# Attention edge loop: pooled PSUM banks for the two counting chains, and Vector operands for destination ids, attention weights and exponentials read from PSUM

A Trainium2 kernel in raw Bass, reviewed for correctness before it was run.

## The reference

~~~python
import numpy as np
import jax
import jax.numpy as jnp
def _softmax(x, axis=-1):
    return jax.nn.softmax(x, axis=axis)
def _gelu(x):
    return jax.nn.gelu(x, approximate=True)
def _silu(x):
    return jax.nn.silu(x)
def _sigmoid(x):
    return jax.nn.sigmoid(x)
def _layernorm(x, axis=-1, eps=1e-05):
    m = jnp.mean(x, axis=axis, keepdims=True)
    v = jnp.var(x, axis=axis, keepdims=True)
    return (x - m) / jnp.sqrt(v + eps)
def _scatter_add(tgt, idx, src, axis=0):
    return tgt.at[idx].add(src)
def _segment_sum(src, seg, n):
    return jax.ops.segment_sum(src, seg, n)
kernel_name = 'mk_gnn_preln_d4_gnn_r8_3beef2'
def setup_inputs(seed: int=0):
    np.random.seed(seed)
    _w = jnp.asarray
    def _rec_inputs():
        import jax
        import jax.numpy as jnp
        _gk = jax.random.key(seed)
        x = -0.0005121 + 1.001 * jax.random.normal(jax.random.fold_in(_gk, 1), (6250, 64), jnp.float32)
        src = jax.random.randint(jax.random.fold_in(_gk, 2), (200000,), 0, 6250, jnp.int32)
        dst = jax.random.randint(jax.random.fold_in(_gk, 3), (200000,), 0, 6250, jnp.int32)
        _o = jnp.argsort(dst, stable=True)
        src = src[_o]
        dst = dst[_o]
        edge_attr_16 = 0.000254156 + 0.999948 * jax.random.normal(jax.random.fold_in(_gk, 11), (200000, 16), jnp.float32)
        edge_attr_64 = -6.74381e-05 + 0.999835 * jax.random.normal(jax.random.fold_in(_gk, 12), (200000, 64), jnp.float32)
        return (x, src, dst, edge_attr_16, edge_attr_64)
    x, src, dst, edge_attr_16, edge_attr_64 = _rec_inputs()
    def _L0_gnn_setup():
        import jax, jax.numpy as jnp
        import numpy as np
        N, E = (6250, 100000)
        NODE_DIM, EDGE_DIM, HEADS = (64, 16, 4)
        C = NODE_DIM // HEADS
        NEG_SLOPE = 0.2
        BN_EPS = 1e-05
        key = jax.random.key(seed)
        ks = jax.random.split(key, 12)
        glorot = lambda k, shape: jax.random.normal(k, shape, jnp.float32) * np.sqrt(2.0 / (shape[0] + shape[-1]))
        return {'x': jax.random.normal(ks[0], (N, NODE_DIM), jnp.float32), 'edge_index': jax.random.randint(ks[1], (2, E), 0, N, jnp.int32), 'edge_attr': jax.random.normal(ks[2], (E, EDGE_DIM), jnp.float32), 'W_l': glorot(ks[3], (NODE_DIM, HEADS * C)), 'b_l': jnp.zeros((HEADS * C,), jnp.float32), 'W_r': glorot(ks[4], (NODE_DIM, HEADS * C)), 'b_r': jnp.zeros((HEADS * C,), jnp.float32), 'W_e': glorot(ks[5], (EDGE_DIM, HEADS * C)), 'att': glorot(ks[6], (HEADS, C)), 'bias': jnp.zeros((HEADS * C,), jnp.float32), 'gamma': jnp.ones((NODE_DIM,), jnp.float32), 'beta': jnp.zeros((NODE_DIM,), jnp.float32)}
    _L0_gnn_all = _L0_gnn_setup()
    _L0_gnn_in = {k: v for k, v in _L0_gnn_all.items() if k in ('W_l', 'b_l', 'W_r', 'b_r', 'W_e', 'att', 'bias', 'gamma', 'beta')}
    del _L0_gnn_all
    def _L1_gnn_setup():
        import jax, jax.numpy as jnp
        import numpy as np
        N_NODES = 12500
        N_EDGES = 200000
        IN_DIM = 64
        OUT_DIM = 64
        T_STEPS = 4
        W_SCALE = 0.01
        key = jax.random.key(seed)
        k0, k1, k2, k3, k4, k5 = jax.random.split(key, 6)
        Xv = jax.random.normal(k0, (N_NODES, IN_DIM), dtype=jnp.float32)
        edge_index = jax.random.randint(k1, (2, N_EDGES), 0, N_NODES, dtype=jnp.int64)
        W1 = jax.random.normal(k2, (OUT_DIM, IN_DIM), dtype=jnp.float32) * W_SCALE
        W2 = jax.random.normal(k3, (OUT_DIM, OUT_DIM), dtype=jnp.float32) * W_SCALE
        W3 = jax.random.normal(k4, (OUT_DIM, OUT_DIM), dtype=jnp.float32) * W_SCALE
        W4 = jax.random.normal(k5, (OUT_DIM, 1), dtype=jnp.float32) * W_SCALE
        return {'Xv': Xv, 'edge_index': edge_index, 'W1': W1, 'W2': W2, 'W3': W3, 'W4': W4}
    _L1_gnn_all = _L1_gnn_setup()
    _L1_gnn_in = {k: v for k, v in _L1_gnn_all.items() if k in ('W1', 'W2', 'W3', 'W4')}
    del _L1_gnn_all
    def _L2_gnn_setup():
        import jax, jax.numpy as jnp
        import numpy as np
        N_NODES = 6250
        N_EDGES = 156250
        D_NODE = 64
        D_EDGE = 64
        M_OUT = 64
        U_OUT = 64
        key = jax.random.key(seed)
        k1, k2, k3, k4, k5, k6 = jax.random.split(key, 6)
        H = jax.random.normal(k1, (N_NODES, D_NODE), dtype=jnp.float32)
        Xe = jax.random.normal(k2, (N_EDGES, D_EDGE), dtype=jnp.float32)
        id_Xe = jax.random.randint(k3, (2, N_EDGES), 0, N_NODES, dtype=jnp.int64)
        M_W = jax.random.normal(k4, (M_OUT, D_NODE + D_EDGE), dtype=jnp.float32) * 0.05
        M_b = jnp.zeros((M_OUT,), dtype=jnp.float32)
        U_W = jax.random.normal(k5, (U_OUT, D_NODE + M_OUT), dtype=jnp.float32) * 0.05
        U_b = jnp.zeros((U_OUT,), dtype=jnp.float32)
        return {'H': H, 'Xe': Xe, 'id_Xe': id_Xe, 'M_W': M_W, 'M_b': M_b, 'U_W': U_W, 'U_b': U_b}
    _L2_gnn_all = _L2_gnn_setup()
    _L2_gnn_in = {k: v for k, v in _L2_gnn_all.items() if k in ('M_W', 'M_b', 'U_W', 'U_b')}
    del _L2_gnn_all
    def _L3_gnn_setup():
        import jax, jax.numpy as jnp
        import numpy as np
        N_NODES = 12500
        N_EDGES = 200000
        D_IN = 64
        D_OUT = 64
        K_HOPS = 2
        key = jax.random.key(seed)
        k1, k2, k3, k4 = jax.random.split(key, 4)
        x = jax.random.normal(k1, (N_NODES, D_IN), dtype=jnp.float32)
        W = jax.random.normal(k2, (D_OUT, D_IN), dtype=jnp.float32) * (1.0 / np.sqrt(D_IN))
        b = jax.random.normal(k3, (D_OUT,), dtype=jnp.float32) * 0.01
        edge_index = jax.random.randint(k4, (2, N_EDGES), 0, N_NODES, dtype=jnp.int64)
        return {'x': x, 'W': W, 'b': b, 'edge_index': edge_index}
    _L3_gnn_all = _L3_gnn_setup()
    _L3_gnn_in = {k: v for k, v in _L3_gnn_all.items() if k in ('W', 'b')}
    del _L3_gnn_all
    return {'x': x, 'src': src, 'dst': dst, 'edge_attr_16': edge_attr_16, 'edge_attr_64': edge_attr_64, 'L0_gnn_W_l': _L0_gnn_in['W_l'], 'L0_gnn_b_l': _L0_gnn_in['b_l'], 'L0_gnn_W_r': _L0_gnn_in['W_r'], 'L0_gnn_b_r': _L0_gnn_in['b_r'], 'L0_gnn_W_e': _L0_gnn_in['W_e'], 'L0_gnn_att': _L0_gnn_in['att'], 'L0_gnn_bias': _L0_gnn_in['bias'], 'L0_gnn_gamma': _L0_gnn_in['gamma'], 'L0_gnn_beta': _L0_gnn_in['beta'], 'L1_gnn_W1': _L1_gnn_in['W1'], 'L1_gnn_W2': _L1_gnn_in['W2'], 'L1_gnn_W3': _L1_gnn_in['W3'], 'L1_gnn_W4': _L1_gnn_in['W4'], 'L2_gnn_M_W': _L2_gnn_in['M_W'], 'L2_gnn_M_b': _L2_gnn_in['M_b'], 'L2_gnn_U_W': _L2_gnn_in['U_W'], 'L2_gnn_U_b': _L2_gnn_in['U_b'], 'L3_gnn_W': _L3_gnn_in['W'], 'L3_gnn_b': _L3_gnn_in['b']}
def reference(x, src, dst, edge_attr_16, edge_attr_64, L0_gnn_W_l, L0_gnn_b_l, L0_gnn_W_r, L0_gnn_b_r, L0_gnn_W_e, L0_gnn_att, L0_gnn_bias, L0_gnn_gamma, L0_gnn_beta, L1_gnn_W1, L1_gnn_W2, L1_gnn_W3, L1_gnn_W4, L2_gnn_M_W, L2_gnn_M_b, L2_gnn_U_W, L2_gnn_U_b, L3_gnn_W, L3_gnn_b):
    import jax
    import jax.numpy as jnp
    def _L0_gnn_ref(x, edge_index, edge_attr, W_l, b_l, W_r, b_r, W_e, att, bias, gamma, beta):
        import jax, jax.numpy as jnp
        import numpy as np
        N, E = (6250, 100000)
        NODE_DIM, EDGE_DIM, HEADS = (64, 16, 4)
        C = NODE_DIM // HEADS
        NEG_SLOPE = 0.2
        BN_EPS = 1e-05
        src, dst = (edge_index[0], edge_index[1])
        n = x.shape[0]
        xl = (x @ W_l + b_l).reshape(n, HEADS, C)
        xr = (x @ W_r + b_r).reshape(n, HEADS, C)
        e = (edge_attr @ W_e).reshape(-1, HEADS, C)
        g = jax.nn.leaky_relu(xl[src] + xr[dst] + e, NEG_SLOPE)
        logits = jnp.einsum('ehc,hc->eh', g, att)
        amax = jax.ops.segment_max(logits, dst, num_segments=n)
        ex = jnp.exp(logits - amax[dst])
        denom = jax.ops.segment_sum(ex, dst, num_segments=n)
        alpha = ex / (denom[dst] + 1e-16)
        msg = xl[src] * alpha[..., None]
        out = jax.ops.segment_sum(msg, dst, num_segments=n).reshape(n, HEADS * C) + bias
        mean = out.mean(axis=0)
        var = out.var(axis=0)
        out = (out - mean) * jax.lax.rsqrt(var + BN_EPS) * gamma + beta
        return jax.nn.gelu(out + x, approximate=False)
    def _L1_gnn_ref(Xv, edge_index, W1, W2, W3, W4):
        import jax, jax.numpy as jnp
        import numpy as np
        N_NODES = 12500
        N_EDGES = 200000
        IN_DIM = 64
        OUT_DIM = 64
        T_STEPS = 4
        W_SCALE = 0.01
        n = Xv.shape[0]
        row = edge_index[0]
        col = edge_index[1]
        deg = jax.ops.segment_sum(jnp.ones(row.shape, Xv.dtype), row, num_segments=n)
        w4 = W4[:, 0]
        v3 = deg[:, None] * jax.nn.relu(w4)[None, :] @ W3.T
        base = Xv @ W1.T + v3
        emb = jnp.zeros((n, W1.shape[0]), Xv.dtype)
        for _ in range(T_STEPS):
            neigh = jax.ops.segment_sum(emb[col], row, num_segments=n)
            emb = jax.nn.relu(base + neigh @ W2.T)
        return emb
    def _L2_gnn_ref(H, Xe, id_Xe, M_W, M_b, U_W, U_b):
        import jax, jax.numpy as jnp
        import numpy as np
        N_NODES = 6250
        N_EDGES = 156250
        D_NODE = 64
        D_EDGE = 64
        M_OUT = 64
        U_OUT = 64
        features = H[id_Xe[0]]
        M_in = jnp.concatenate([features, Xe], axis=1)
        Y = jax.nn.relu(M_in @ M_W.T + M_b)
        Z = jax.ops.segment_sum(Y, id_Xe[1], num_segments=H.shape[0])
        U_in = jnp.concatenate([H, Z], axis=1)
        H_next = jax.nn.relu(U_in @ U_W.T + U_b)
        return H_next
    def _L3_gnn_ref(x, W, b, edge_index):
        import jax, jax.numpy as jnp
        import numpy as np
        N_NODES = 12500
        N_EDGES = 200000
        D_IN = 64
        D_OUT = 64
        K_HOPS = 2
        n = x.shape[0]
        self_loops = jnp.arange(n, dtype=edge_index.dtype)
        row = jnp.concatenate([edge_index[0], self_loops])
        col = jnp.concatenate([edge_index[1], self_loops])
        ones = jnp.ones(row.shape[0], dtype=x.dtype)
        deg = jax.ops.segment_sum(ones, col, num_segments=n)
        deg_inv_sqrt = jnp.where(deg > 0, jax.lax.rsqrt(deg), 0.0).astype(x.dtype)
        norm = deg_inv_sqrt[row] * deg_inv_sqrt[col]
        h = x
        for _ in range(K_HOPS):
            h = jax.ops.segment_sum(norm[:, None] * h[row], col, num_segments=n)
        out = h @ W.T + b
        return jax.nn.relu(out)
    edge_index = jnp.stack([src, dst])
    h = jnp.maximum(_layernorm(x, axis=-1), 0.0)
    x = x + _L0_gnn_ref(h, edge_index, edge_attr_16, L0_gnn_W_l, L0_gnn_b_l, L0_gnn_W_r, L0_gnn_b_r, L0_gnn_W_e, L0_gnn_att, L0_gnn_bias, L0_gnn_gamma, L0_gnn_beta)
    h = jnp.maximum(_layernorm(x, axis=-1), 0.0)
    x = x + _L1_gnn_ref(h, edge_index, L1_gnn_W1, L1_gnn_W2, L1_gnn_W3, L1_gnn_W4)
    h = jnp.maximum(_layernorm(x, axis=-1), 0.0)
    x = x + _L2_gnn_ref(h, edge_attr_64, edge_index, L2_gnn_M_W, L2_gnn_M_b, L2_gnn_U_W, L2_gnn_U_b)
    h = jnp.maximum(_layernorm(x, axis=-1), 0.0)
    x = x + _L3_gnn_ref(h, L3_gnn_W, L3_gnn_b, edge_index)
    return x
_drawn_inputs = setup_inputs
def setup_inputs(seed=0):
    import zlib
    import numpy as np
    out = dict(_drawn_inputs(seed))
    spreads = {'L0_gnn_b_l': (0.0, 0.8),
     'L0_gnn_b_r': (0.0, 0.8),
     'L0_gnn_bias': (0.0, 2.0),
     'L0_gnn_gamma': (1.0, 0.2),
     'L0_gnn_beta': (0.0, 0.1),
     'L2_gnn_M_b': (0.0, 0.1),
     'L2_gnn_U_b': (0.0, 0.287)}
    factors = {'L1_gnn_W4': 3.681, 'L3_gnn_b': 31.124}
    for name, (base, spread) in spreads.items():
        noise = np.random.default_rng([zlib.crc32(name.encode()), seed]).standard_normal(out[name].shape)
        drawn = base * np.exp(spread * noise) if base else spread * noise
        out[name] = jnp.asarray(drawn.astype(out[name].dtype))
    for name, factor in factors.items():
        out[name] = (out[name] * factor).astype(out[name].dtype)
    return out
~~~

## The kernel before

This version passed the check below.

Parts that the change does not touch are left out, as marked.

~~~python
from contextlib import ExitStack
import concourse.bass as bass
from concourse import mybir
F32 = mybir.dt.float32
BF16 = mybir.dt.bfloat16
I32 = mybir.dt.int32
F16 = mybir.dt.float16
ALU = mybir.AluOpType
ACT = mybir.ActivationFunctionType
AX_X = mybir.AxisListType.X
P = 128
D = 64
N = 6250
NT = (N + P - 1) // P
NP = NT * P
E = 200000
HEADS, C = 4, 16
G = 8
NCH = 1568
EP = NCH * P
NG = NCH // G
PAD = NP - 1
WIN = 8
HI = P // WIN
LO = NP // HI
NW = NP // WIN
ITEMS = NCH + NW - 1
IT = (ITEMS + P - 1) // P
CH = 2
CI = 1176
CJ = 6
CB = 7
SLOTS = (6, 6, 6, 4, 6, 6, 4, 4)
CR = 7
NI = CH * CI
BIG = 3.0e38
GB, GQ = 28, 7
NQ = GB // GQ
NBT = NCH // GB
W0 = D + HEADS + 1
APART = 2.0 ** 100
ZW = 1056
ZB = 14
ZR = (EP + NP) * D // (P * ZW * ZB)
BN_EPS = 1e-5
OUTSIDE = 1.0e6
CP, CQ = 112, NCH // 112
ROUND = 1.5 * 2.0 ** 23
PT7 = 7
PIECE = NT // PT7
# ... lines 51 to 66 left out
class Stage:
# ... lines 68 to 79 left out
    def sb(self, name, shape, dt=F32):
        return self.ctx.enter_context(self.nc.sbuf_tensor(f"{self.name}_{name}", shape, dt))
    def ps(self, name, shape, dt=F32):
        return self.ctx.enter_context(self.nc.psum_tensor(f"{self.name}_{name}", shape, dt))
    def sem(self, name):
        self.sems.append(self.ctx.enter_context(self.nc.semaphore(f"{self.name}_{name}")))
        return self.sems[-1]
    def gather_sem(self, g, name):
        return g.top.ctx.enter_context(self.nc.semaphore(f"{self.name}_{name}"))
# ... lines 89 to 162 left out
def node_table(nc, g, name, src, w, width, bias_row, outs, norm=True, after=None, beside=None):
    with Stage(nc, name) as st:
# ... lines 165 to 181 left out
        PT = 4
        PW = 512 // width
        tg = [range(a, min(a + PT, NT)) for a in range(0, NT, PT)]
        wg = [range(a, min(a + PW, NT)) for a in range(0, NT, PW)]
        with st.block() as block:
# ... lines 187 to 192 left out
            def _(sp):
                sp.dma_start(ws[0:D, :], w).then_inc(s_w, 16)
                if bias_row is not None:
                    sp.dma_start(ws[D:D + 1, :], bias_row).then_inc(s_w, 16)
                sp.wait_ge(s_w, 16 if bias_row is None else 32)
                sp.wait_ge(s_mc, len(wg))
                for k, o in enumerate(outs):
# ... lines 200 to 202 left out
            def _(pe):
# ... lines 204 to 209 left out
                K = D if bias_row is None else D + 1
                pe.wait_ge(s_w, 16 if bias_row is None else 32)
                pe.wait_ge(s_one, 1)
                pe.wait_ge(s_tc, len(tg))
# ... lines 214 to 247 left out
class Degrees:
    J, R, HALF = 28, 2, NCH // 2
    def __init__(self, nc, g, st, part):
        self.nc, self.g, self.part = nc, g, part
        J, R = self.J, self.R
# ... lines 253 to 289 left out
    def sums(self, pe):
        J, R = self.J, self.R
# ... lines 292 to 422 left out
def expand_rows(nc, g, st, res):
    TB = NCH // 14
# ... lines 425 to 463 left out
                nc.gpsimd.indirect_dma_start(out=g.xe, in_=res[:, t, D:2 * D], in_offset=None,
                                             out_offset=bass.IndirectOffsetOnAxis(ap=sc_row[:, t:t + 1], axis=0))\
                    .then_inc(s_sc, 16)
            pool.wait_ge(s_tg, 16 * 14)
            pool.wait_ge(s_sc, 16 * NT)
def turns(eng, n, turn):
    turn(0)
    with eng.Fori(1, n - 1) as i:
        turn(i)
    turn(n - 1)
def edge_loop(nc, g):
    R, GH = 2, GB * HEADS
    at0 = [sum(SLOTS[:t]) for t in range(len(SLOTS) + 1)]
    PLACE = {6: range(6), 4: (0, 1, 3, 4)}
    SL = R * NQ
    TURNS = NBT // R
    LAST = NBT - 1
    with Stage(nc, "att") as st:
        dst = st.sb("dst", [P, NCH])
        we = st.sb("we", [GQ * 16, GQ * D])
        att = st.sb("att", [P, D])
        c_row2 = st.sb("c_row2", [P, P, 2], F16)
        c_lo2 = st.sb("c_lo2", [P, LO, 2], F16)
        acc = [[st.sb(f"acc{c}_{b}", [P, LO], BF16) for b in range(CR)] for c in range(CH)]
        msg = st.sb("msg", [P, GB, W0])
        with Stage(nc, "attc") as sc:
            dst_i = sc.sb("dst_i", [P, NCH], I32)
            c_lo_i = sc.sb("c_lo_i", [P, LO], I32)
            s_c, s_k, s_one, s_io = (sc.sem(k) for k in ("c", "k", "one", "io"))
            with sc.block() as block:
                @block.sync
                def _(sp):
                    sp.dma_start(dst_i[:, :], g.d["dst_cols"]).then_inc(s_c, 16)
                    sp.dma_start(att[:, :], g.d["L0_att"].partition_broadcast(P)).then_inc(s_c, 16)
                    sp.wait_ge(s_one, 1)
                    for j in range(GQ):
# ... lines 500 to 503 left out
                def _(pool):
                    nc.gpsimd.iota(c_lo_i[:, :], [[1, LO]], base=0, channel_multiplier=0).then_inc(s_io, 1)
                @block.vector
                def _(dve):
                    nc.vector.memset(we[:, :], 0.0).then_inc(s_one, 1)
                    nc.vector.memset(msg[:, :, :], 1.0).then_inc(s_one, 1)
                    for c in range(CH):
                        nc.vector.memset(acc[c][CR - 1][:, :], 0.0).then_inc(s_one, 1)
                    dve.wait_ge(s_io, 1)
                    for k in range(2):
                        nc.vector.tensor_copy(c_lo2[:, :, k], c_lo_i[:, :]).then_inc(s_one, 1)
                        nc.vector.tensor_copy(c_row2[:, :, k], g.count[:, :]).then_inc(s_one, 1)
                    dve.wait_ge(s_k, 1)
                    nc.vector.tensor_copy(dst[:, :], dst_i[:, :]).then_inc(s_one, 1)
        ix = [st.sb(f"ix{s}", [P, GB], I32) for s in range(R)]
        ends = st.sb("ends", [GH, P + 2], I32)
        dall = [st.sb(f"dall{k}", [P, GQ, P], I32) for k in range(NQ)]
        ea = [st.sb(f"ea{k}", [GQ * 16, P]) for k in range(NQ)]
        xe = [st.sb(f"xe{k}", [P, GQ, D]) for k in range(NQ)]
        S = [st.sb(f"S{s}", [P, GB, P]) for s in range(R)]
        gl = [st.sb(f"gl{s}", [P, GB, D]) for s in range(R)]
        t1 = st.sb("t1", [P, GQ, D])
        t2 = st.sb("t2", [P, GQ, D])
        L = [st.sb(f"L{s}", [P, HEADS, GB]) for s in range(R)]
        apart = st.sb("apart", [GH, P + 1])
        fw = st.sb("fw", [GH, P])
        top_ = st.sb("top", [GH, P])
        ex = st.sb("ex", [GH, P])
        xb = st.sb("xb", [P, 2 * GH])
        o = [st.sb(f"o{s}", [P, GB, W0 + HEADS]) for s in range(R)]
        ohv = [[st.sb(f"ohv{c}_{h}", [P, CJ, P, 2], BF16) for h in range(2)] for c in range(CH)]
        ohl = [[st.sb(f"ohl{c}_{h}", [P, CJ // 2, LO, 2], BF16) for h in range(2)] for c in range(CH)]
        pl = [st.ps(f"pl{k}", [P, 512]) for k in range(2)]
        pt = st.ps("pt", [P, 512])
        pm = st.ps("pm", [P, 512])
        pc = [[st.ps(f"pc{c}_{b}", [P, 512]) for b in range(2)] for c in range(CH)]
        LT = pt[0:GH, 0:P]
        exb = xb[:, 0:GH].rearrange("p (h c) -> p c h", h=HEADS)
        topb = xb[:, GH:2 * GH].rearrange("p (h c) -> p c h", h=HEADS)
        s_step, s_go = st.sem("step"), st.sem("go")
        s_S, s_pl, s_t1, s_L, s_LT, s_sub, s_exp, s_back, s_xb, s_exm, s_msg, s_sum, s_ev, s_top = (st.sem(k) for k in (
            "S", "pl", "t1", "L", "LT", "sub", "exp", "back", "xb", "exm", "msg", "sum", "ev", "top"))
        s_ends = st.sem("ends")
        s_out = [st.sem(f"out{s}") for s in range(R)]
        s_ix = [st.sem(f"ix{s}") for s in range(R)]
        s_dall = [st.sem(f"dall{k}") for k in range(NQ)]
        s_ea, s_xe = ([st.sem(f"{k}{q}") for q in range(NQ)] for k in ("ea", "xe"))
        s_gl = [[st.gather_sem(g, f"gl{s}{k}") for k in range(NQ)] for s in range(R)]
        s_oh, s_mm, s_acc = ([st.sem(f"{k}{c}") for c in range(CH)] for k in ("oh", "mm", "acc"))
        s_st = [[st.sem(f"st{c}_{b}") for b in range(CR)] for c in range(CH)]
        def known(n, under):
            return isinstance(n, int) and n < under
        with st.block() as block:
            @block.sync
            def _(sp):
                def turn(i):
                    for m in range(CB * CJ):
                        for c in range(CH):
                            row = sp.value_load(g.flush[0:1, bass.ds(i * (CB * CJ) + (c * CI + m), 1)])
                            sp.wait_ge(s_acc[c], i * (CB * CJ) + (m + 1))
                            sp.dma_start(g.A[bass.ds(row, P), :], acc[c][m % CR][:, :],
                                         bounds_check="skip_entire_dma").then_inc(s_st[c][m % CR], 16)
                turns(sp, TURNS, turn)
                for c in range(CH):
                    for b in range(CR):
                        sp.wait_ge(s_st[c][b], 16 * (CI // CR))
            @block.gpsimd
            def _(pool):
                def turn(i):
                    for s in range(R):
                        pool.wait_ge(s_ix[s], i * 16 + 16)
                        for k in range(NQ):
                            if not known(i, 1):
                                pool.wait_ge(s_msg, i * SL + (s * NQ + k + 1 - SL))
                            pool.sem_inc(s_go, 1)
                            for j in range(GQ):
                                c = k * GQ + j
                                nc.gpsimd.indirect_dma_start(
                                    out=gl[s][:, c, :], out_offset=None, in_=g.tab_l,
                                    in_offset=bass.IndirectOffsetOnAxis(ap=ix[s][:, c:c + 1], axis=0))\
                                    .then_inc(s_gl[s][k], 16)
                turns(pool, TURNS, turn)
            @block.tensor
            def _(pe):
                def item(i, t, c, m):
                    n = i * (CB * CJ) + (at0[t] + m)
                    h = t % 2
                    if m == 0:
                        pe.wait_ge(s_oh[c], i * (2 * SL) + (2 * t + 2))
                    if not known(n, 2):
                        pe.wait_ge(s_acc[c], n + (-1))
                    nc.tensor.matmul(pc[c][m % 2][:, 0:LO], ohv[c][h][:, m, :, 0], ohl[c][h][:, m // 2, :, m % 2],
                                     start=True, stop=False)
                    wait_reuse(pe, s_acc[c], n)
                    nc.tensor.matmul(pc[c][m % 2][:, 0:LO], ohv[c][h][:, m, :, 1], acc[c][(at0[t] + m - 1) % CR][:, :],
                                     start=False, stop=True).then_inc(s_mm[c], 1)
                def attributes(i, t):
                    k = t % NQ
                    n = i * SL + t
                    if not known(n, 2):
                        pe.wait_ge(s_t1, n - 1)
                    pe.wait_ge(s_ea[k], i * (16 * R) + (16 * (t // NQ) + 16))
                    nc.tensor.matmul(pl[k % 2][:, 0:GQ * D], ea[k][:, :], we[:, :], start=True, stop=False,
                                     skip_group_check=True)
                    pe.wait_ge(s_S, n + 1)
                    pe.wait_ge(s_xe[k], i * (16 * R) + (16 * (t // NQ) + 16))
                def expand(t, j):
                    k = t % NQ
                    mm = nc.tensor.matmul(pl[k % 2][:, j * D:(j + 1) * D], S[t // NQ][:, k * GQ + j, :], xe[k][:, j, :],
                                          start=False, stop=j == GQ - 1, skip_group_check=True)
                    if j == GQ - 1:
                        mm.then_inc(s_pl, 1)
                def scores(b, s):
                    wait_reuse(pe, s_xb, b)
                    pe.wait_ge(s_L, b + 1)
                    nc.tensor.transpose(LT, L[s][:, :, :].rearrange("p h c -> p (h c)"), g.ident[:, :]).then_inc(s_LT, 1)
                def back(b):
                    pe.wait_ge(s_exp, b + 1)
                    nc.tensor.transpose(pt[:, P:P + GH], ex[:, :], g.ident[0:GH, 0:GH])
                    nc.tensor.transpose(pt[:, P + GH:P + 2 * GH], top_[:, :], g.ident[0:GH, 0:GH]).then_inc(s_back, 1)
                def sums(b, s, q, js):
                    n = b * NQ + q
                    if js[0] == 0:
                        wait_reuse(pe, s_ev, n)
                        pe.wait_ge(s_exm, b + 1)
                        pe.wait_ge(s_msg, n + 1)
                    for j in js:
                        mm = nc.tensor.matmul(pm[:, j * W0:(j + 1) * W0], S[s][:, q * GQ + j, :],
# ... lines 632 to 634 left out
                def turn(i):
                    for t in range(SL):
                        s, k = divmod(t, NQ)
                        b = i * R + s
                        first, second = not known(b, 1), not known(b, 2)
                        place = PLACE[SLOTS[t]]
                        for m in range(CJ):
                            if m in place:
                                for c in range(CH):
                                    item(i, t, c, place.index(m))
                            if m == 0:
# ... lines 646 to 653 left out
                            if k == 3 and first and m in (0, 1, 3, 4):
                                sums(b - 1, 1 - s, m // 3, range(0, 4) if m % 3 == 0 else range(4, GQ))
                            if k < 2 and second and m in (0, 1):
                                sums(b - 2, s, 2 + k, range(0, 4) if m == 0 else range(4, GQ))
                turns(pe, TURNS, turn)
                for q in (2, 3):
                    sums(LAST - 1, (LAST - 1) % R, q, range(GQ))
                scores(LAST, LAST % R)
                back(LAST)
                for q in range(NQ):
                    sums(LAST, LAST % R, q, range(GQ))
            @block.vector
            def _(dve):
                v = nc.vector
                def same(i, t):
                    s, k = divmod(t, NQ)
                    n = i * SL + t
                    if not known(n, SL):
                        dve.wait_ge(s_sum, n + (1 - SL))
                    dve.wait_ge(s_dall[k], i * (16 * R) + (16 * s + 16))
                    v.tensor_tensor(S[s][:, k * GQ:(k + 1) * GQ, :], dall[k][:, :, :],
                                    spread(dst[:, bass.ds(i * (R * GB) + t * GQ, GQ)].unsqueeze(2), [P, GQ, P]),
                                    ALU.is_equal).then_inc(s_S, 1)
                def items(i, t, c):
                    h, w = t % 2, SLOTS[t]
                    n0 = i * (CB * CJ) + (c * CI + at0[t])
                    if not known(i, 1) or t >= 2:
                        dve.wait_ge(s_mm[c], i * (CB * CJ) + (at0[t - 1] if t >= 2 else (-SLOTS[SL - 1], 0)[t]))
                    v.tensor_tensor(ohv[c][h][:, 0:w, :, :], spread(c_row2[:, :, :].unsqueeze(1), [P, w, P, 2]),
                                    spread(g.vals[:, bass.ds(n0, w), :].unsqueeze(2), [P, w, P, 2]), ALU.is_equal)\
                        .then_inc(s_oh[c], 1)
                    v.tensor_tensor(ohl[c][h][:, 0:w // 2, :, :], spread(c_lo2[:, :, :].unsqueeze(1), [P, w // 2, LO, 2]),
                                    spread(g.lo[:, bass.ds(n0, w)].rearrange("p (j two) -> p j two", two=2).unsqueeze(2),
                                           [P, w // 2, LO, 2]), ALU.is_equal).then_inc(s_oh[c], 1)
                def logits(i, n, b, s, k):
                    step = InOrder(dve, s_step, n * 3 + (b * 4 + 4))
                    dve.wait_ge(s_pl, n + 1)
                    dve.wait_ge(s_gl[s][k], i * (16 * GQ) + 16 * GQ)
                    v.tensor_tensor(t1[:, :, :], pl[k % 2][:, 0:GQ * D].rearrange("p (c d) -> p c d", d=D),
                                    gl[s][:, k * GQ:(k + 1) * GQ, :], ALU.add).then_inc(s_t1, 1)
                    dve.wait_ge(s_t1, n + 1)
                    step(v.scalar_tensor_tensor(out=t2[:, :, :], in0=t1[:, :, :], scalar=0.2, in1=t1[:, :, :],
                                                op0=ALU.mult, op1=ALU.max))
                    step(v.tensor_tensor(t2[:, :, :], t2[:, :, :], spread(att[:, :].unsqueeze(1), [P, GQ, D]),
                                         ALU.mult))
                    step(v.tensor_reduce(L[s][:, :, k * GQ:(k + 1) * GQ].rearrange("p h g -> p g h"),
                                         t2[:, :, :].rearrange("p g (h c) -> p g h c", c=C), AX_X, ALU.add))
                    if k == NQ - 1:
                        dve.sem_inc(s_L, 1)
                def softmax(b, n):
                    step = InOrder(dve, s_step, n * 3 + (b * 4 + 4))
                    dve.wait_ge(s_ends, b * (16 * HEADS) + 16 * HEADS)
                    step(v.tensor_tensor(apart[:, :], ends[:, 0:P + 1], ends[:, 1:P + 2], ALU.subtract))
                    step(v.tensor_scalar(apart[:, :], apart[:, :], APART, None, ALU.mult))
                    dve.wait_ge(s_LT, b + 1)
                    wait_reuse(dve, s_exp, b)
                    step(v.tensor_tensor_scan(fw[:, :], apart[:, 0:P], LT, -BIG, ALU.add, ALU.max))
                    wait_reuse(dve, s_back, b)
                    step(v.tensor_tensor_scan(top_[:, ::-1], apart[:, 1:P + 1][:, ::-1], fw[:, ::-1], -BIG,
                                              ALU.add, ALU.max))
                    v.tensor_tensor(fw[:, :], LT, top_[:, :], ALU.subtract).then_inc(s_sub, 1)
                def messages(b, s):
                    wait_reuse(dve, s_sum, b * NQ)
                    dve.wait_ge(s_xb, b + 1)
                    for k in range(NQ):
                        v.tensor_tensor(
                            msg[:, k * GQ:(k + 1) * GQ, 0:D].rearrange("p g (h c) -> p g h c", c=C),
                            gl[s][:, k * GQ:(k + 1) * GQ, :].rearrange("p g (h c) -> p g h c", c=C),
                            spread(exb[:, k * GQ:(k + 1) * GQ, :].unsqueeze(3), [P, GQ, HEADS, C]), ALU.mult)\
                            .then_inc(s_msg, 1)
                def turn(i):
                    for t in range(SL):
                        s, k = divmod(t, NQ)
                        b = i * R + s
                        same(i, t)
                        for c in range(CH):
                            items(i, t, c)
                        if k == 1 and known(b, 1):
                            v.memset(apart[:, :], 0.0).then_inc(s_step, 4)
                        elif k == 1:
                            softmax(b - 1, i * SL + (t - 1))
                        if k == 2 and not known(b, 1):
                            messages(b - 1, 1 - s)
                        if t:
                            logits(i, i * SL + (t - 1), b if k else b - 1, s if k else 1 - s, (k - 1) % NQ)
                        elif not known(i, 1):
                            logits(i - 1, i * SL + (-1), b - 1, 1, NQ - 1)
                turns(dve, TURNS, turn)
                logits(TURNS - 1, NBT * NQ - 1, LAST, LAST % R, NQ - 1)
                softmax(LAST, NBT * NQ)
                messages(LAST, LAST % R)
            @block.scalar
            def _(act):
                def load_group(n, k, s, i):
                    c0 = n * GQ
                    if not known(n, NQ):
                        act.wait_ge(s_pl, n + (1 - NQ))
                    act.dma_start(ea[k][:, :], g.d["ea16"][bass.ds(c0 * 16, GQ * 16), :]).then_inc(s_ea[k], 16)
                    act.dma_start(xe[k][:, :, :], g.xe[0:EP, :].rearrange("(p c) d -> p c d", p=P)
                                  [:, bass.ds(c0, GQ), :]).then_inc(s_xe[k], 16)
                def load_dst(n, k):
                    c0 = n * GQ
                    if not known(n, NQ):
                        act.wait_ge(s_S, n + (1 - NQ))
                    act.dma_start(dall[k][:, :, :].rearrange("p g e -> p (g e)"),
                                  g.d["dst"][bass.ds(c0 * P, GQ * P)].partition_broadcast(P)).then_inc(s_dall[k], 16)
                def load_index(b, s, done):
                    for k in range(NQ):
                        wait_reuse(act, s_gl[s][k], done)
                    act.dma_start(ix[s][:, :], g.d["src_cols"][:, bass.ds(b * GB, GB)]).then_inc(s_ix[s], 16)
                def load_ends(b):
                    wait_reuse(act, s_sub, b)
                    for h in range(HEADS):
                        act.dma_start(ends[h * GB:(h + 1) * GB, :], g.d["dst_edges"][bass.ds(b * GB, GB), :])\
                            .then_inc(s_ends, 16)
                def weights(b):
                    act.wait_ge(s_sub, b + 1)
                    wait_reuse(act, s_back, b)
                    nc.scalar.activation(ex[:, :], fw[:, :], ACT.Exp).then_inc(s_exp, 1)
                def by_edge(b, s, i):
                    wait_reuse(act, s_msg, b * NQ)
                    wait_reuse(act, s_exm, b)
                    wait_reuse(act, s_top, b)
                    wait_reuse(act, s_sum, b * NQ)
                    wait_reuse(act, s_out[s], i * 16)
                    act.wait_ge(s_back, b + 1)
                    nc.scalar.activation(xb[:, :], pt[:, P:P + 2 * GH], ACT.Copy).then_inc(s_xb, 1)
                    act.wait_ge(s_xb, b + 1)
                    nc.scalar.activation(msg[:, :, D:D + HEADS], exb, ACT.Copy).then_inc(s_exm, 1)
                    nc.scalar.activation(o[s][:, :, W0:W0 + HEADS], topb, ACT.Copy).then_inc(s_top, 1)
                def keep_sums(b, s, q):
                    act.wait_ge(s_sum, b * NQ + (q + 1))
                    nc.scalar.activation(o[s][:, q * GQ:(q + 1) * GQ, 0:W0],
                                         pm[:, 0:GQ * W0].rearrange("p (c w) -> p c w", w=W0), ACT.Copy).then_inc(s_ev, 1)
                    if q == NQ - 1:
                        act.wait_ge(s_ev, b * NQ + NQ)
                        act.wait_ge(s_top, b + 1)
                        act.dma_start(g.tot0[:, bass.ds(b * GB, GB), :], o[s][:, :, :]).then_inc(s_out[s], 16)
                def count(i, t, c, m):
                    n, times = at0[t] + m, CB * CJ // CR
                    wait_reuse(act, s_st[c][n % CR], i * (16 * times) + 16 * (n // CR))
                    act.wait_ge(s_mm[c], i * (CB * CJ) + (n + 1))
                    nc.scalar.activation(acc[c][n % CR][:, :], pc[c][m % 2][:, 0:LO], ACT.Copy).then_inc(s_acc[c], 1)
                def turn(i):
                    if known(i, 1):
                        load_index(0, 0, 0)
                        load_index(1, 1, 0)
                        load_ends(0)
                        for n in range(3):
                            load_dst(n, n)
                            load_group(n, n, 0, 0)
                    final = isinstance(i, int) and i == TURNS - 1
                    for t in range(SL):
                        s, k = divmod(t, NQ)
                        b = i * R + s
                        first, second = not known(b, 1), not known(b, 2)
                        if not (final and t + 3 >= SL):
                            load_dst(i * SL + (t + 3), (k + 3) % NQ)
                        place = PLACE[SLOTS[t]]
                        for m in range(CJ):
                            if m in place:
                                for c in range(CH):
                                    count(i, t, c, place.index(m))
                            if m == 1 and not (final and t + 3 >= SL):
                                load_group(i * SL + (t + 3), (k + 3) % NQ, s, i)
                            if k == 1 and first and m == 4:
# ... lines 820 to 822 left out
                            if k == 2 and first and m == 3:
                                load_ends(b)
                            if k == 1 and m == 4 and first and not (final and s == 1):
                                load_index(b + 1, 1 - s, i * (16 * GQ) + (0 if s == 0 else 16 * GQ))
                            if k == 3 and first and m in (2, 5):
                                keep_sums(b - 1, 1 - s, m // 3)
# ... lines 829 to 837 left out
                for s in range(R):
                    act.wait_ge(s_out[s], 16 * TURNS)
        old = st.sb("old", [P, LO], BF16)
        s_old, s_sm, s_join = (st.sem(k) for k in ("old", "sm", "join"))
        with st.block() as block:
            @block.sync
            def _(sp):
                row = sp.value_load(g.joinw[0:1, 0:1], min_val=0, max_val=(NW - 1) * P)
                sp.dma_start(old[:, :], g.A[bass.ds(row, P), :]).then_inc(s_old, 16)
                sp.wait_ge(s_sm, 1)
                sp.dma_start(g.A[bass.ds(row, P), :], old[:, :]).then_inc(s_join, 16)
                sp.wait_ge(s_join, 16)
            @block.vector
            def _(dve):
                dve.wait_ge(s_old, 16)
                nc.vector.scalar_tensor_tensor(out=old[:, :], in0=acc[0][CR - 1][:, :], scalar=g.joink[:, 0:1],
                                               in1=old[:, :], op0=ALU.mult, op1=ALU.add).then_inc(s_sm, 1)
def sum_chunks(nc, g, name, wb):
    with Stage(nc, name) as st:
        R, RB = 2, 4
        KB, TB = 4, 4
        blocks = [range(q, min(q + KB, NT)) for q in range(0, NT, KB)]
        NK = len(blocks)
        halves = (range(0, (NK + 1) // 2), range((NK + 1) // 2, NK))
        dst_i = st.sb("dst_i", [P, NCH], I32)
        dst = st.sb("dst", [P, NCH])
        wbs = st.sb("wbs", [D, D])
        eye = st.sb("eye", [P, P], BF16)
# ... lines 866 to 868 left out
        S = [st.sb(f"S{s}", [P, G, P]) for s in range(RB)]
# ... lines 870 to 876 left out
        pm = [st.ps(f"pm{s}", [P, G, D]) for s in range(R)]
        pt = [st.ps(f"pt{k}", [P, 512]) for k in range(TB)]
        s_c, s_k, s_one, s_go, s_tp, s_tv = (st.sem(k) for k in ("c", "k", "one", "go", "tp", "tv"))
        s_msg, s_mm, s_ev, s_a, s_st, s_mb, s_t1 = (
# ... lines 881 to 887 left out
        with st.block() as block:
# ... lines 889 to 895 left out
            def _(dve):
                nc.vector.tensor_copy(eye[:, :], g.ident[:, :]).then_inc(s_one, 1)
                dve.wait_ge(s_k, 1)
                nc.vector.tensor_copy(dst[:, :], dst_i[:, :]).then_inc(s_one, 1)
        def steps(eng, body):
            for h in range(2):
# ... lines 902 to 907 left out
        with st.block() as block:
            @block.sync
            def _(sp):
                def body(u, dt, b, n, h):
                    if h == 0:
                        if not (isinstance(dt, int) and dt < 2):
                            sp.wait_ge(s_tp, dt * NK + (-NK))
                        sp.dma_start(a[b][:, :], Arows[bass.ds(dt * P, P), :]).then_inc(s_a[b], 16)
                    for s in range(R):
                        c0 = u * (R * G) + s * G
                        q = h * R + s
                        wait_reuse(sp, s_gl[q], dt * (16 * G))
                        sp.dma_start(ixs[q][:, :], g.d["src_cols"][:, bass.ds(c0, G)]).then_inc(s_ix[q], 16)
                        wait_reuse(sp, s_S[q], dt)
                        sp.dma_start(dall[q][:, :, :].rearrange("p g e -> p (g e)"),
                                     g.d["dst"][bass.ds(c0 * P, G * P)].partition_broadcast(P)).then_inc(s_da[q], 16)
                        wait_earlier(sp, s_mb[s], u)
                        sp.dma_start(ea[q][:, :], g.d["ea64T"][:, bass.ds(c0 * P, G * P)]).then_inc(s_ea[q], 16)
                steps(sp, body)
            @block.vector
# ... lines 928 to 944 left out
            def _(pe):
                def body(u, dt, b, n, h):
# ... lines 947 to 963 left out
                    for s in range(R):
                        wait_reuse(pe, s_ev[s], u)
                        pe.wait_ge(s_S[h * R + s], dt + 1)
                        pe.wait_ge(s_msg[s], u + 1)
                        for j in range(G):
                            mm = nc.tensor.matmul(pm[s][:, j, :], S[h * R + s][:, j, :], msg[h * R + s][:, j, :],
# ... lines 970 to 973 left out
            def _(act):
                def body(u, dt, b, n, h):
# ... lines 976 to 987 left out
                    for s in range(R):
                        wait_earlier(act, s_mm[s], u)
                        act.wait_ge(s_t1[s], u + 1)
                        nc.scalar.activation(msg[h * R + s][:, :, :], t1[h * R + s][:, :, :], ACT.Relu)\
                            .then_inc(s_msg[s], 1)
                    for s in range(R):
                        c0 = u * (R * G) + s * G
                        q = h * R + s
                        wait_reuse(act, s_out[q], dt * 16)
                        act.wait_ge(s_mm[s], u + 1)
                        nc.scalar.activation(o[q][:, :, :], pm[s][:, :, :], ACT.Copy).then_inc(s_ev[s], 1)
                        act.wait_ge(s_ev[s], u + 1)
                        act.dma_start(tot_rows(g, c0), o[q][:, :, :]).then_inc(s_out[q], 16)
# ... lines 1001 to 1021 left out
def combine_chunks(nc, g, name, W, U):
    tot = g.tot64.rearrange("p c w -> (p c) w")
    carries = g.car64
    FIRST = 36
    B = 14
    BP = NCH // B
    with Stage(nc, name) as st:
        lrow = st.sb("lrow", [BP, B, W])
        LT = st.sb("LT", [W, NCH])
# ... lines 1031 to 1033 left out
        CT = st.sb("CT", [W, NCH])
        crow = st.sb("crow", [BP, B, W])
        V = st.sb("V", [P, NT, W])
# ... lines 1037 to 1040 left out
        with st.block() as block:
# ... lines 1042 to 1052 left out
            def _(pe):
                pe.wait_ge(s_l, 16)
                for b in range(B):
                    if b >= 2:
                        pe.wait_ge(s_tc, b - 1)
                    nc.tensor.transpose(pt[b % 2][0:W, 0:BP], lrow[:, b, :], g.ident[0:BP, 0:BP]).then_inc(s_t, 1)
                pe.wait_ge(s_d, 2)
                for b in range(B):
# ... lines 1061 to 1064 left out
            def _(dve):
                for b in range(B):
                    dve.wait_ge(s_t, b + 1)
                    nc.vector.tensor_copy(LT[:, b * BP:(b + 1) * BP], pt[b % 2][0:W, 0:BP]).then_inc(s_tc, 1)
                step = InOrder(dve, s_d)
                dve.wait_ge(s_m, 32)
# ... lines 1071 to 1073 left out
                for b in range(B):
                    dve.wait_ge(s_t, B + b + 1)
                    nc.vector.tensor_copy(crow[:, b, :], pt[b % 2][0:BP, 0:W]).then_inc(s_tc, 1)
                full = [P, NT, W]
                dve.wait_ge(s_g, 16 * NT)
# ... lines 1079 to 1098 left out
def combine_softmax(nc, g, name, U):
    tot = g.tot0.rearrange("p c w -> (p c) w")
    carries = g.car0
    FIRST = 36
    B = 14
    BP = NCH // B
    W, WM = W0, W0 + HEADS
    with Stage(nc, name) as st:
        lrow = st.sb("lrow", [BP, B, WM])
        lmax = st.sb("lmax", [BP, B, W])
        LT = st.sb("LT", [W, NCH])
        LM = st.sb("LM", [W, NCH])
# ... lines 1111 to 1113 left out
        CM = st.sb("CM", [W, NCH])
        f1 = st.sb("f1", [W, NCH])
        CT = st.sb("CT", [W, NCH])
        crow = st.sb("crow", [BP, B, WM])
        V = st.sb("V", [P, NT, WM])
# ... lines 1119 to 1125 left out
        with st.block() as block:
# ... lines 1127 to 1137 left out
            def _(pe):
                pe.wait_ge(s_l, 16)
                for b in range(2 * B):
# ... lines 1141 to 1144 left out
                    a = lrow[:, b, 0:W] if b < B else lmax[:, b - B, :]
                    nc.tensor.transpose(pt[b % 2][0:W, 0:BP], a, g.ident[0:BP, 0:BP]).then_inc(s_t, 1)
                pe.wait_ge(s_d, 12)
                for b in range(2 * B):
# ... lines 1149 to 1153 left out
            def _(dve):
# ... lines 1155 to 1162 left out
                for b in range(2 * B):
                    dve.wait_ge(s_t, b + 1)
                    to = LT if b < B else LM
                    v.tensor_copy(to[:, b % B * BP:(b % B + 1) * BP], pt[b % 2][0:W, 0:BP]).then_inc(s_tc, 1)
                dve.wait_ge(s_m, 32)
                step(v.tensor_tensor(m[:, :], mi[:, :], mp[:, :], ALU.not_equal))
# ... lines 1169 to 1322 left out
def item_columns(nc, g, rows):
    dr, sr, cur, near, win, s_b = rows.dr, rows.sr, rows.cur, rows.near, g.win, rows.s_b
    with Stage(nc, "itemc") as st:
# ... lines 1326 to 1330 left out
        with st.block() as block:
# ... lines 1332 to 1337 left out
            def _(dve):
# ... lines 1339 to 1353 left out
                for k, to in enumerate((g.vals[:, :, 0], g.lo[:, :])):
                    for n, r in enumerate(range(0, IT, 4)):
                        m = min(4 * P, NI - r * P)
                        dve.wait_ge(s_t, k * 5 + n + 1)
                        v.tensor_copy(to[:, r * P:r * P + m],
                                      pt[(k * 5 + n) % 2][:, :, :].rearrange("p k e -> p (k e)")[:, 0:m]).then_inc(s_tc, 1)
                dve.wait_ge(s_b, 32)
                step(v.tensor_tensor(near[:, :], cur[:, :], near[:, :], ALU.is_equal))
# ... lines 1362 to 1390 left out
def layer1(nc, g):
    PASSES, GR = 3, NT // PIECE
    CW = PIECE * P
    with Stage(nc, "l1") as st:
# ... lines 1395 to 1444 left out
        STEP = 6
        MORE = STEP * GR
        def known(n, under):
            return isinstance(n, int) and n < under
        def groups(eng, p, body):
# ... lines 1450 to 1539 left out
def node_product(nc, g, name, srcs, w, out, post=None):
    K = D * len(srcs)
# ... lines 1542 to 1607 left out
def layer2(nc, g):
    node_table(nc, g, "tab2", g.h, g.d["L2_MhT"], D, g.d["L2_Mb"], [g.tab_l])
    sum_chunks(nc, g, "sum2", g.d["L2_MxT"])
    with Stage(nc, "l2") as st:
        Z = st.sb("Z", [P, NT, D])
# ... lines 1613 to 1625 left out
def hops(nc, g, y):
    R, TURNS = PIECE, NT // PIECE
    HOPS = 2
    with Stage(nc, "l3") as st:
# ... lines 1630 to 1646 left out
        FIRST, STEP = 2, 6
        NEXT = FIRST + STEP * TURNS
# ... lines 1649 to 1716 left out
def scratch(nc, g):
    def dram(name, shape, dt=F32):
        return nc.dram_tensor(name, shape, dt).ap()
# ... lines 1720 to 1833 left out
def kernel(**inputs):
# ... lines 1835 to 1838 left out
    for name, a in lay_out(inputs).items():
        arrays[f"in_{name}"] = a
        d[name] = nc.dram_tensor(f"in_{name}", a.shape, mybir.dt.from_np(a.dtype), kind="ExternalInput").ap()
    out = nc.dram_tensor("out_x", (N, D), F32, kind="ExternalOutput").ap()
# ... lines 1843 to 1846 left out
~~~

## The change

The two counting chains in `edge_loop` now share a rotation of three PSUM banks instead of owning two each, which frees one bank, `pd`. That bank holds a copy of the attention vector and of the current batch's destination ids. The Vector engine therefore takes the second operand of `same`, `logits` and `messages` from PSUM instead of SBUF, which keeps it off the SBUF interface it shares with GpSimd's gathers. `messages` reads the transposed exponentials straight from `pt` once `back` has written them, without waiting for the Scalar engine's SBUF copy.

~~~diff
--- before.py
+++ after.py
@@ -472,8 +472,9 @@
         turn(i)
     turn(n - 1)
 def edge_loop(nc, g):
     R, GH = 2, GB * HEADS
+    PCB = 3
     at0 = [sum(SLOTS[:t]) for t in range(len(SLOTS) + 1)]
     PLACE = {6: range(6), 4: (0, 1, 3, 4)}
     SL = R * NQ
     TURNS = NBT // R
@@ -535,16 +536,19 @@
         ohl = [[st.sb(f"ohl{c}_{h}", [P, CJ // 2, LO, 2], BF16) for h in range(2)] for c in range(CH)]
         pl = [st.ps(f"pl{k}", [P, 512]) for k in range(2)]
         pt = st.ps("pt", [P, 512])
         pm = st.ps("pm", [P, 512])
-        pc = [[st.ps(f"pc{c}_{b}", [P, 512]) for b in range(2)] for c in range(CH)]
+        pc = [st.ps(f"pc{b}", [P, 512]) for b in range(PCB)]
+        pd = st.ps("pd", [P, 512])
         LT = pt[0:GH, 0:P]
         exb = xb[:, 0:GH].rearrange("p (h c) -> p c h", h=HEADS)
+        exbp = pt[:, P:P + GH].rearrange("p (h c) -> p c h", h=HEADS)
+        attp, dstp = pd[:, 0:D], pd[:, D:D + R * GB]
         topb = xb[:, GH:2 * GH].rearrange("p (h c) -> p c h", h=HEADS)
         s_step, s_go = st.sem("step"), st.sem("go")
         s_S, s_pl, s_t1, s_L, s_LT, s_sub, s_exp, s_back, s_xb, s_exm, s_msg, s_sum, s_ev, s_top = (st.sem(k) for k in (
             "S", "pl", "t1", "L", "LT", "sub", "exp", "back", "xb", "exm", "msg", "sum", "ev", "top"))
-        s_ends = st.sem("ends")
+        s_ends, s_pd = st.sem("ends"), st.sem("pd")
         s_out = [st.sem(f"out{s}") for s in range(R)]
         s_ix = [st.sem(f"ix{s}") for s in range(R)]
         s_dall = [st.sem(f"dall{k}") for k in range(NQ)]
         s_ea, s_xe = ([st.sem(f"{k}{q}") for q in range(NQ)] for k in ("ea", "xe"))
@@ -589,14 +593,15 @@
                     n = i * (CB * CJ) + (at0[t] + m)
                     h = t % 2
                     if m == 0:
                         pe.wait_ge(s_oh[c], i * (2 * SL) + (2 * t + 2))
-                    if not known(n, 2):
-                        pe.wait_ge(s_acc[c], n + (-1))
-                    nc.tensor.matmul(pc[c][m % 2][:, 0:LO], ohv[c][h][:, m, :, 0], ohl[c][h][:, m // 2, :, m % 2],
+                    bank = pc[(2 * (at0[t] + m) + c) % PCB]
+                    if not known(n, 2 - c):
+                        pe.wait_ge(s_acc[1 - c], n + (-1 if c == 0 else 0))
+                    nc.tensor.matmul(bank[:, 0:LO], ohv[c][h][:, m, :, 0], ohl[c][h][:, m // 2, :, m % 2],
                                      start=True, stop=False)
                     wait_reuse(pe, s_acc[c], n)
-                    nc.tensor.matmul(pc[c][m % 2][:, 0:LO], ohv[c][h][:, m, :, 1], acc[c][(at0[t] + m - 1) % CR][:, :],
+                    nc.tensor.matmul(bank[:, 0:LO], ohv[c][h][:, m, :, 1], acc[c][(at0[t] + m - 1) % CR][:, :],
                                      start=False, stop=True).then_inc(s_mm[c], 1)
                 def attributes(i, t):
                     k = t % NQ
                     n = i * SL + t
@@ -614,8 +619,9 @@
                     if j == GQ - 1:
                         mm.then_inc(s_pl, 1)
                 def scores(b, s):
                     wait_reuse(pe, s_xb, b)
+                    wait_reuse(pe, s_msg, b * NQ)
                     pe.wait_ge(s_L, b + 1)
                     nc.tensor.transpose(LT, L[s][:, :, :].rearrange("p h c -> p (h c)"), g.ident[:, :]).then_inc(s_LT, 1)
                 def back(b):
                     pe.wait_ge(s_exp, b + 1)
@@ -670,10 +676,14 @@
                     n = i * SL + t
                     if not known(n, SL):
                         dve.wait_ge(s_sum, n + (1 - SL))
                     dve.wait_ge(s_dall[k], i * (16 * R) + (16 * s + 16))
+                    if k == 0:
+                        v.tensor_copy(dstp[:, s * GB:(s + 1) * GB], dst[:, bass.ds(i * (R * GB) + t * GQ, GB)])\
+                            .then_inc(s_pd, 1)
+                        dve.wait_ge(s_pd, i * R + (s + 2))
                     v.tensor_tensor(S[s][:, k * GQ:(k + 1) * GQ, :], dall[k][:, :, :],
-                                    spread(dst[:, bass.ds(i * (R * GB) + t * GQ, GQ)].unsqueeze(2), [P, GQ, P]),
+                                    spread(dstp[:, t * GQ:(t + 1) * GQ].unsqueeze(2), [P, GQ, P]),
                                     ALU.is_equal).then_inc(s_S, 1)
                 def items(i, t, c):
                     h, w = t % 2, SLOTS[t]
                     n0 = i * (CB * CJ) + (c * CI + at0[t])
@@ -693,9 +703,9 @@
                                     gl[s][:, k * GQ:(k + 1) * GQ, :], ALU.add).then_inc(s_t1, 1)
                     dve.wait_ge(s_t1, n + 1)
                     step(v.scalar_tensor_tensor(out=t2[:, :, :], in0=t1[:, :, :], scalar=0.2, in1=t1[:, :, :],
                                                 op0=ALU.mult, op1=ALU.max))
-                    step(v.tensor_tensor(t2[:, :, :], t2[:, :, :], spread(att[:, :].unsqueeze(1), [P, GQ, D]),
+                    step(v.tensor_tensor(t2[:, :, :], t2[:, :, :], spread(attp.unsqueeze(1), [P, GQ, D]),
                                          ALU.mult))
                     step(v.tensor_reduce(L[s][:, :, k * GQ:(k + 1) * GQ].rearrange("p h g -> p g h"),
                                          t2[:, :, :].rearrange("p g (h c) -> p g h c", c=C), AX_X, ALU.add))
                     if k == NQ - 1:
@@ -713,14 +723,14 @@
                                               ALU.add, ALU.max))
                     v.tensor_tensor(fw[:, :], LT, top_[:, :], ALU.subtract).then_inc(s_sub, 1)
                 def messages(b, s):
                     wait_reuse(dve, s_sum, b * NQ)
-                    dve.wait_ge(s_xb, b + 1)
+                    dve.wait_ge(s_back, b + 1)
                     for k in range(NQ):
                         v.tensor_tensor(
                             msg[:, k * GQ:(k + 1) * GQ, 0:D].rearrange("p g (h c) -> p g h c", c=C),
                             gl[s][:, k * GQ:(k + 1) * GQ, :].rearrange("p g (h c) -> p g h c", c=C),
-                            spread(exb[:, k * GQ:(k + 1) * GQ, :].unsqueeze(3), [P, GQ, HEADS, C]), ALU.mult)\
+                            spread(exbp[:, k * GQ:(k + 1) * GQ, :].unsqueeze(3), [P, GQ, HEADS, C]), ALU.mult)\
                             .then_inc(s_msg, 1)
                 def turn(i):
                     for t in range(SL):
                         s, k = divmod(t, NQ)
@@ -737,8 +747,9 @@
                         if t:
                             logits(i, i * SL + (t - 1), b if k else b - 1, s if k else 1 - s, (k - 1) % NQ)
                         elif not known(i, 1):
                             logits(i - 1, i * SL + (-1), b - 1, 1, NQ - 1)
+                v.tensor_copy(attp, att[:, :]).then_inc(s_pd, 1)
                 turns(dve, TURNS, turn)
                 logits(TURNS - 1, NBT * NQ - 1, LAST, LAST % R, NQ - 1)
                 softmax(LAST, NBT * NQ)
                 messages(LAST, LAST % R)
@@ -792,9 +803,9 @@
                 def count(i, t, c, m):
                     n, times = at0[t] + m, CB * CJ // CR
                     wait_reuse(act, s_st[c][n % CR], i * (16 * times) + 16 * (n // CR))
                     act.wait_ge(s_mm[c], i * (CB * CJ) + (n + 1))
-                    nc.scalar.activation(acc[c][n % CR][:, :], pc[c][m % 2][:, 0:LO], ACT.Copy).then_inc(s_acc[c], 1)
+                    nc.scalar.activation(acc[c][n % CR][:, :], pc[(2 * n + c) % PCB][:, 0:LO], ACT.Copy).then_inc(s_acc[c], 1)
                 def turn(i):
                     if known(i, 1):
                         load_index(0, 0, 0)
                         load_index(1, 1, 0)
~~~

## The check

The check is the build for the chip, then a run in the instruction-level simulator with its race detector on. The run must end, and the outputs must be finite and agree with the reference within bounds. The ways it can end:

A. it passes
B. a data race: two accesses to the same memory (SBUF, PSUM or DRAM) that nothing orders, a PSUM bank conflict among them
C. a semaphore race: a wait that different increments can meet, or an increment or clear that is not ordered with a wait and can change what the wait sees
D. deadlock or hang: instructions wait on each other for ever, whether the build finds the cycle, the simulator stops, or the run times out
E. NaN or inf turns up in an output or on the way
F. wrong values: finite, but they differ from the reference by more than the check allows
G. a read of memory that was never written or still holds another tile's data, or an access out of bounds
H. the build refuses the kernel: no space, an operand or instruction that the hardware rules do not allow, or a check of the builder such as low-precision accumulation
I. the chip stops the program with an error

## The review, before the run

**Bank `pt`: least trust.**
- PE writes LT into columns 0:128 (`scores`) and the transposed `ex` and `top_` into columns 128:352 (`back`). All of it is one 2 KiB bank.
- Before, `messages` read `xb` in SBUF after `dve.wait_ge(s_xb, b + 1)`, so ACT was the only reader of columns 128:352.
- Now `messages` reads `exbp = pt[:, P:P + GH]` after `dve.wait_ge(s_back, b + 1)`. ACT's `by_edge` reads `pt[:, P:P + 2 * GH]` after `act.wait_ge(s_back, b + 1)`.
- Both are released by the same increment, and neither waits for the other. ACT's `wait_reuse(act, s_msg, b * NQ)` covers only `messages(b - 1)`. DVE no longer looks at `s_xb`.
- The Trainium skill's page "PSUM — Partial Sum Buffer" says two engines on one bank and quadrant collide, with a ScalarE read against a VectorE read included. Both accesses here span all 128 partitions.
- In steady state DVE runs `logits`, `same` and two `items` between `softmax(b-1)` and `messages(b-1)`, so ACT's copy may finish first. Nothing enforces that.
- At the tail, `softmax(LAST)` is followed at once by `messages(LAST)`, which then sits on `s_back`. ACT's remaining work for LAST needs that same `s_back`, so both reads can start together.
- The values would agree, since both only read. What matters is whether the detector counts two readers of a bank as a conflict.

**`pt` against PE writes: safe.** `scores(b)` waits for `s_xb` ≥ b and, newly, `s_msg` ≥ 4b, so both readers of batch b-1 are done. `back(b)` follows through `s_exp`. The new wait cannot deadlock: DVE issues `messages(b-1)` before the last `logits` of batch b, and `scores(b)` already waits for that one's `s_L`.

**Three-bank rotation: safe.**
- Items run in order g = 2n + c, and bank g % 3 was last used by g - 3.
- For c = 0 that is chain 1, item n-2, which needs `s_acc[1]` ≥ n-1. For c = 1 it is chain 0, item n-1, which needs `s_acc[0]` ≥ n. The code waits for exactly these.
- `known(n, 2 - c)` skips only n = 0, 1 for c = 0 and n = 0 for c = 1, which are the first uses of the three banks.
- One turn has 84 items and 84 % 3 = 0, so indices local to a turn agree across trips. `count` uses the same formula.
- Each start/stop pair closes before the bank's next user. The waits are implied by earlier `wait_reuse(pe, s_acc[c], n)` calls, so they add no cycle.

**Bank `pd`: safe.**
- Only DVE touches it. It holds 64 + 56 = 120 fp32 columns, inside one bank.
- `s_pd` is 1 after the `attp` copy and rises by 1 per batch. The wait `i * R + (s + 2)` is 2, 3, 4, 5, … and matches exactly. All increments come from one engine.
- The overwrite of a half follows the `s_sum` wait for batch b-2. That chain passes through `s_S` for all four groups, so the old readers have finished.
- Indices agree: t·7 = s·28 at k = 0, and the last slice ends at 27·56 + 56 = 1568.
- Every column read has been written first.

**Space and operands: safe.** The banks are pl 2, pt, pm, pc 3 and pd, 8 in all. Each changed DVE instruction has one PSUM input. `exbp` has the same shape and strides as `exb`. The new writes to PSUM are fp32.

**Numerics: safe.** `attp` and `dstp` are fp32 copies, and `exbp` holds what ACT copied into `xb`.

A 35%, B 56%, C 2%, D 2%, E 0.5%, F 1.5%, G 1%, H 1.5%, I 0.5%

Forecast: B.

## The result

The version failed with a data race.

~~~text
PsumBankConflict: PSUM bank conflict (core 0): Activation READ(att_pt) and the earlier DVE READ(att_pt) both use PSUM bank 2, partitions 0-31, and nothing orders them: the earlier instruction is DVE instruction #338 and engine Activation is only synchronized with DVE instructions through #325. Two engines may not access one 2048-byte PSUM bank within the same 32-partition quadrant at the same time, reads included and whether or not their bytes overlap (here partitions 0-127 on DVE and 0-127 on Activation): the bank is one single-ported RAM per partition and the hardware does not arbitrate. On trn2 the NEFF runs to completion and NRT reports TRAINIUM_NC_ERROR_TYPE_PSUM_COLLISION (NRT_EXEC_COMPLETED_WITH_ERR, code 1004), a colliding read can return corrupted data and a colliding Activation or DVE write is mostly dropped; measured for every pairing of a PE write, an Activation read or write and a DVE read or write in one block, clean across quadrants and across banks. Order the two with a semaphore wait, or put them on different banks. (neuron-cc's scheduler fences such pairs, in a pass concourse does not run; Tile serializes the accesses to each PSUM bank.)
Prior Instruction I-6782 : DVE TensorTensor out=[dt.float32@att_msg_set+1449:[[1932, 128], [69, 7], [1, 64]]] in=[dt.float32@att_gl0_set+1344:[[1792, 128], [1, 448]], dt.float32@att_pt_set+149:[[512, 128], [1, 7], [28, 4], [0, 16]]] op=AluOpType.mult  update:S[att_msg]++1
Current Instruction I-7833 : ACT Activation wait:S[att_back]>=1 out=[dt.float32@att_xb_set:[[224, 128], [1, 224]]] in=[dt.float32@att_pt_set+128:[[512, 128], [1, 224]], 0, 1, 0] func=ActivationFunctionType.Copy  update:S[att_xb]++1
~~~

## The repair

A later version passed the same check. Against the failing version:

~~~diff
--- before.py
+++ after.py
@@ -718,19 +718,19 @@
                     dve.wait_ge(s_LT, b + 1)
                     wait_reuse(dve, s_exp, b)
                     step(v.tensor_tensor_scan(fw[:, :], apart[:, 0:P], LT, -BIG, ALU.add, ALU.max))
                     wait_reuse(dve, s_back, b)
                     step(v.tensor_tensor_scan(top_[:, ::-1], apart[:, 1:P + 1][:, ::-1], fw[:, ::-1], -BIG,
                                               ALU.add, ALU.max))
                     v.tensor_tensor(fw[:, :], LT, top_[:, :], ALU.subtract).then_inc(s_sub, 1)
                 def messages(b, s):
                     wait_reuse(dve, s_sum, b * NQ)
-                    dve.wait_ge(s_back, b + 1)
+                    dve.wait_ge(s_xb, b + 1)
                     for k in range(NQ):
                         v.tensor_tensor(
                             msg[:, k * GQ:(k + 1) * GQ, 0:D].rearrange("p g (h c) -> p g h c", c=C),
                             gl[s][:, k * GQ:(k + 1) * GQ, :].rearrange("p g (h c) -> p g h c", c=C),
                             spread(exbp[:, k * GQ:(k + 1) * GQ, :].unsqueeze(3), [P, GQ, HEADS, C]), ALU.mult)\
                             .then_inc(s_msg, 1)
                 def turn(i):
                     for t in range(SL):
                         s, k = divmod(t, NQ)
~~~

## Why

The fault is a pair of unordered reads of the PSUM tile `pt`, one from the Vector engine and one from the Scalar engine.

`by_edge` reads the tile on the Scalar engine: `act.wait_ge(s_back, b + 1)`, then `nc.scalar.activation(xb[:, :], pt[:, P:P + 2 * GH], ACT.Copy).then_inc(s_xb, 1)`. The change made `messages` a second reader. It takes `exbp = pt[:, P:P + GH]...` as an operand and waits with `dve.wait_ge(s_back, b + 1)`. PE's second transpose in `back` raises `s_back`, and that one increment frees both readers. Before the change `messages` waited on `s_xb` and read `xb` in SBUF, so DVE did not read this part of `pt` at all.

The message can be placed by arithmetic.

- The Activation waits for `S[att_back]>=1`, so it is `by_edge` with b = 0.
- The DVE operand starts at `att_pt_set+149`, which is 128 + 3·7. The msg offset 1449 is 21·69 and the gl offset 1344 is 21·64. This is the fourth multiply, k = 3, on `gl0`.
- A later batch on `gl0` would need `back(2)`. That follows `scores(2)`, whose `wait_reuse(pe, s_xb, b)` already needs the early copies. So the DVE instruction belongs to `messages(0, 0)`, issued at t = 6 of `turn(0)`.
- From the last instruction of `softmax(0)` to that multiply, DVE issues four in `logits`, one in `same`, four in `items` and four in `messages`. That is thirteen, and 338 − 325 = 13. If separate waits are not numbered, #325 is the subtract that raises `s_sub`, the last DVE work the Scalar engine was known to follow.

Nothing on the Scalar side closes the gap. `wait_reuse(act, s_msg, b * NQ)` concerns only earlier batches' messages, and for b = 0 its count is zero. Nothing on the DVE side closes it either, because DVE no longer looked at `s_xb`.

The repair changes one line, back to `dve.wait_ge(s_xb, b + 1)` in `messages`. `s_xb` is raised by the very activation that reads `pt`, so the Scalar read of batch b is complete before DVE's reads of batch b begin. In the other direction, the existing wait on `s_msg` in `by_edge` holds the Scalar read of the next batch until this batch's four multiplies are done. The two engines then alternate on the bank. This is a real ordering and does not merely silence the checker.

The repair keeps `exbp` as the operand, so DVE still reads the exponentials from PSUM. Only the early start on `s_back` is given up. `wait_reuse(pe, s_msg, b * NQ)` in `scores` stays in the passing version; DVE remains a reader that PE must not overwrite. It did not cause the fault.

The three-bank rotation `pc`, the bank `pd` and the semaphore `s_pd` are identical in the failing and passing versions and have nothing to do with the fault.

The evidence does not settle how far apart the two reads were in time; the message says only that nothing orders them. It also does not show what the restored wait costs in speed.

## On a chip

Yes, whenever the two reads overlap in time: the Trainium skill's page "PSUM — Partial Sum Buffer" reports that a ScalarE read against a VectorE read of one bank and quadrant raised `PSUM_COLLISION` (status 1004) in every execute measured, and that colliding readers mostly get wrong data. Both reads here cover all 128 partitions of one bank. Whether they would overlap in this kernel's timing on a chip is not shown.

## The review in hindsight

The review found the fault and chose the right letter. The deciding step was: "Both are released by the same increment, and neither waits for the other." It also checked that the Scalar engine's `s_msg` wait reaches no further than the previous batch, which rules out one line that might have ordered the pair.

One statement is wrong: "The values would agree, since both only read." The skill page the review cites says colliding readers mostly get wrong data, so the race is not harmless to the values. That same page counts reads against reads, which left less reason to give a pass 35%.

The review also looked for the overlap mainly at the tail and said that in steady state, with nothing enforcing it, "ACT's copy may finish first". The run flagged batch 0, with the DVE multiply recorded as the earlier access. Where the two coincide did not matter: the message objects because nothing orders them. The parts the review called safe are unchanged in the version that passed.

## What to carry to other kernels

When an operand moves from an SBUF copy to the PSUM tile it was copied from, the consumer becomes a new reader of that bank, possibly on a different engine from the copy. List every engine that touches the bank, readers included, and find a semaphore that orders each pair. A shared producer increment does not by itself order two readers on different engines that it releases. Making one wait on the other's completion semaphore, as this repair did, orders them within a batch, and the reverse order for the next batch must be enforced as well.
